# A change to a kernel

A Trainium2 kernel in Tile for eight cores. Each change is traced through the code before it is run; then its result is given, and at the end why.

## The inputs

From the reference program:

~~~python
kernel_name = 'mk_seq_postln_d1_jaxref_r8_1ed4a5'
~~~

The reference program's inputs, by name, type and shape, before any split over the cores:

~~~text
L0_attn_u: bfloat16 [32, 256, 128]
L0_attn_a_params: bfloat16 [64]
L0_attn_B_w: bfloat16 [128, 128]
L0_attn_C_w: bfloat16 [128, 128]
L0_attn_D: bfloat16 [128]
L0_ffn_router_w: bfloat16 [128, 8]
L0_ffn_router_b: bfloat16 [8]
L0_ffn_sw1: bfloat16 [128, 256]
L0_ffn_sb1: bfloat16 [256]
L0_ffn_sw2: bfloat16 [256, 128]
L0_ffn_sb2: bfloat16 [128]
L0_ffn_rw1: bfloat16 [8, 128, 256]
L0_ffn_rb1: bfloat16 [8, 256]
L0_ffn_rw2: bfloat16 [8, 256, 128]
L0_ffn_rb2: bfloat16 [8, 128]
~~~

## The kernel

This version passes the check below.

~~~python
import math
import ml_dtypes
import numpy as np
from concourse import bass, libnrt, mybir
BF = mybir.dt.bfloat16
F32 = mybir.dt.float32
ALU = mybir.AluOpType
ACTF = mybir.ActivationFunctionType
AX = mybir.AxisListType
ET = mybir.EngineType
NB = 4
S = 256
D = 128
H = 256
E = 8
EPS = 1e-5
ORDER = """
L1_0_0 L1_0_1 EVD2 EVD4 Z1 G_0_0 EV6 UC2 V2 UT3 SQ1 W2 ZT1 L1_0_2 UC3 VAR1 ST2 LG0 V3 G_0_1 MX0 L1_0_3 W3 GT2 G_0_2
L1_0_4 EXS0 G_0_3 EPS1 EO0_0_1 MK0 ST3 TANH0 G_0_4 POW1 L1_0_5 DEN0 Z2 REC0 G_0_5 L1_0_6 EXM0 DG1 ROT8 SQ2 ZS0 MKE0
L1_0_7 ZR0 ZT2 GT3 WT0 EV8 BC1 XW0_0_1 G_0_6 VAR2 L1_0_8 X1 G_0_7 WTT0 EPS2 WTC0 G_0_8 L1_1_0 POW2 Z3 WB0 G_1_0 LG1
L1_1_1 DG2 MX1 SQ3 L1_1_2 L1_1_3 EXS1 ZT3 MK1 ZI0 TANH1 G_1_1 VAR3 BC2 DEN1 EPS3 REC1 G_1_2 POW3 L1_1_8 EXM1 X2
EO0_2_3 G_1_3 MKE1 ZS1 DG3 L1_1_4 G_1_8 ZR1 XW0_2_3 L1_1_5 LG2 G_1_4 L2S0 MX2 L1_1_6 WT1 G_1_5 ADD0_2_3 EXS2 MK2
WTT1 BC3 TANH2 G_1_6 WTC1 DEN2 L1_1_7 WB1 REC2 ZI1 X3 G_1_7 L1_2_0 EXM2 L1_2_1 ZS2 MKE2 G_2_0 L2S1 ZR2 L1_2_2
HP0_6_7 WT2 HD0_4_5 G_2_1 WTT2 L1_2_3 ADD0_0_1 G_2_2 WTC2 L1_2_8 WB2 L2P0_4_5 G_2_3 L1_2_4 G_2_8 L1_2_5 EO2_0_1
G_2_4 G_2_5 L1_2_6 XW2_0_1 L1_2_7 G_2_6 L2P0_6_7 G_2_7 LG3 L1_3_8 BN0 L1_3_0 G_3_8 MX3 L1_3_1 AG0 EXS3 G_3_0 HD1_6_7
HP1_2_3 L1_3_2 G_3_1 L1_3_3 HD1_4_5 L2P1_6_7 TANH3 G_3_2 HD1_0_1 L2P1_4_5 G_3_3 DEN3 EO3_0_1 RS0 REC3 PW0 HD2_6_7
L2P1_2_3 HP2_2_3 EXM3 L2P1_0_1 NB0 ZS3 HD2_4_5 NO0 EO3_2_3 ZR3 BN1 L1_3_4 ZI2 MK3 G_3_4 L2P2_4_5 AG1 MKE3 RS1 WT3
ADD2_0_1 PW1 XW3_0_1 WTT3 L2S2 L2P2_6_7 XW3_2_3 L1_3_5 NO1 L1_3_6 G_3_5 L1_3_7 L2P2_2_3 WTC3 G_3_6 F0 EO3_4_5 G_3_7
BN2 EO3_6 TL AG2 ZI3 XW3_6 L2S3 ADD3_2_3 RS2 XW3_4_5 EO3_7 PW2 ADD3_0_1 XW3_7 ADD3_6 ADD3_4_5 NB2 ADD3_7 NO2 BN3 AG3
F1 RS3 NO3
"""
def input_shard_spec():
    return {"L0_attn_u": (("core_a", "core_b", "hbm"), None, None)}
def _hi_lo(x):
    hi = x.astype(ml_dtypes.bfloat16)
    lo = (x - hi.astype(np.float64)).astype(ml_dtypes.bfloat16)
    return hi, lo
def _constants():
    n = np.arange(128)
    k = np.arange(64)
    f = np.zeros((128, 128))
    f[:64] = np.sqrt(2 / 128) * np.cos(2 * np.pi * np.outer(k, n) / 128)
    f[64:] = -np.sqrt(2 / 128) * np.sin(2 * np.pi * np.outer(k, n) / 128)
    f[0] = np.sqrt(1 / 128)
    f[64] = np.sqrt(1 / 128) * (-1.0) ** n
    jf = np.concatenate([f[64:], -f[:64]], 0)
    ft = np.concatenate([f.T, jf.T], 1)
    sine = np.zeros((128, 128))
    sine[:63] = -2 * np.sin(2 * np.pi * np.outer(np.arange(1, 64), np.arange(128) % 64) / 128)
    shi, slo = _hi_lo(sine)
    ident = np.eye(128).astype(ml_dtypes.bfloat16)
    v = -np.ones(128) / np.sqrt(128)
    v[127] += 1
    refl = np.eye(128) - 2 * np.outer(v, v) / (v @ v)
    q = (np.eye(128) - 1 / 128) @ refl
    q[:, 127] = 0
    hz = refl.copy()
    hz[:, 127] = 0
    hhi, hlo = _hi_lo(hz)
    first = np.concatenate([shi, slo], 1)[:64]
    second = np.concatenate([*_hi_lo(ft), ident, *_hi_lo(q)], 1)
    third = np.concatenate([hhi, hlo, hz.T.astype(ml_dtypes.bfloat16)], 1)
    return [np.ascontiguousarray(a) for a in (first, second, third)]
def kernel(tc, ins, outs):
    nc = tc.nc
    consts = [nc.inline_tensor(a, name=f"const{i}") for i, a in enumerate(_constants())]
    with (
        tc.sbuf_pool(name="keep", bufs=1) as keep,
        tc.sbuf_pool(name="work", bufs=4) as work,
        tc.sbuf_pool(name="hid", bufs=19) as hid,
        tc.psum_pool(name="ph", bufs=3) as psh,
        tc.psum_pool(name="pz", bufs=2) as psz,
        tc.psum_pool(name="pm", bufs=3) as psm,
    ):
        widths = [2, 1, 1]
        every = [keep.tile([128, 8, 256 * w], BF, name=f"every{c}") for c, w in enumerate(widths)]
        mine = [keep.tile([128, w, 2, 128], BF, name=f"mine{c}") for c, w in enumerate(widths)]
        with tc.collective(
            replica_groups=[list(range(8))],
            shared_outs=[t[:] for t in every],
            sems=3,
        ) as cc:
            if True:
                _body(tc, nc, ins, consts, keep, work, hid, psh, psz, psm, every, mine, cc, outs[0])
def _body(tc, nc, ins, consts, keep, work, hid, psh, psz, psm, every, mine, cc, out):
    g = lambda k: ins[k]
    mm = nc.tensor.matmul
    def gm(o, lhsT, rhs, start, stop=True):
        mm(o, lhsT=lhsT, rhs=rhs, start=start, stop=stop, skip_group_check=True)
    def pm(shape, dt=F32):
        return psm.tile(shape, dt, tag="m", name="m")
    def ph_(shape, dt=F32):
        return psh.tile(shape, dt, tag="h", name="h")
    def pz(shape, dt=F32):
        return psz.tile(shape, dt, tag="z", name="z")
    def sb(shape, dt, name):
        return keep.tile(shape, dt, name=name)
    with tc.manual_schedule():
        tt = sb([128, S], F32, "tt")
        nc.gpsimd.iota(tt[:], pattern=[[1, S]], base=0, channel_multiplier=0, allow_small_or_imprecise_dtypes=True)
        cw_sb = sb([128, 128], BF, "cw_sb")
        nc.gpsimd.dma_start(out=cw_sb[:], in_=g("L0_attn_C_w")[:, :])
        c1 = sb([64, 256], BF, "c1")
        nc.sync.dma_start(out=c1[:], in_=consts[0][:, :])
        a_sb = sb([64, 1], BF, "a_sb")
        nc.sync.dma_start(out=a_sb[:], in_=g("L0_attn_a_params").rearrange("(p o) -> p o", o=1))
        b_sb = sb([128, 128], BF, "b_sb")
        nc.sync.dma_start(out=b_sb[:], in_=g("L0_attn_B_w")[:, :])
        c2 = sb([128, 896], BF, "c2")
        nc.sync.dma_start(out=c2[:, 0:640], in_=consts[1][:, 0:640])
        u = g("L0_attn_u")
        u_sb = [sb([128, 2, 2, 128], BF, f"u{c}") for c in range(2)]
        def load_u(c, eng=nc.sync):
            eng.dma_start(
                out=u_sb[c][:],
                in_=u[2 * c : 2 * c + 2].rearrange("b (p j) d -> p b (j d)", j=2),
            )
        load_u(0)
        nc.sync.dma_start(out=c2[:, 640:896], in_=consts[1][:, 640:896])
        d_sb = sb([128, 1], BF, "d_sb")
        nc.gpsimd.dma_start(out=d_sb[:], in_=g("L0_attn_D").rearrange("(p o) -> p o", o=1))
        load_u(1)
        c3 = sb([128, 384], BF, "c3")
        nc.sync.dma_start(out=c3[:], in_=consts[2][:, :])
        wraw = sb([128, 9, H], BF, "wraw")
        rwraw = sb([128, E], BF, "rwraw")
        w1t = sb([128, 9, H], BF, "w1t")
        rwt = sb([128, 2, E], BF, "rwt")
        warm = sb([128, 1], F32, "warm")
        nc.vector.memset(warm[:], 0.0)
        idle = sb([128, 512], BF, "idle")
        nc.vector.memset(idle[:], 0.0)
        half = sb([128, 4], F32, "half")
        nc.vector.memset(half[:, 0:2], 0.5)
        nc.vector.memset(half[:, 2:4], -0.5)
        epsv = sb([128, 1], F32, "epsv")
        nc.vector.memset(epsv[:], EPS)
        one = sb([128, 1], F32, "one")
        nc.vector.memset(one[:], 1.0)
        hpi = sb([128, 1], F32, "hpi")
        nc.vector.memset(hpi[:], math.pi / 2)
        ones = sb([128, 128], BF, "ones")
        nc.vector.memset(ones[:], 1.0 / 128)
        onesf = sb([128, 128], BF, "onesf")
        nc.vector.memset(onesf[:], 1.0)
        nc.vector.memset(rwt[:], 0.0)
        rmat = sb([128, 128], BF, "rmat")
        nc.vector.memset(rmat[:], 0.0)
        nc.scalar.activation(warm[:], warm[:], ACTF.Sin)
        nc.vector.tensor_scalar(tt[:], tt[:], -2.0 / math.pi, None, op0=ALU.mult)
        nc.sync.dma_start(out=wraw[:, 0:4], in_=g("L0_ffn_rw1")[0:4].rearrange("e d h -> d e h"))
        nc.sync.dma_start(out=wraw[:, 4:8], in_=g("L0_ffn_rw1")[4:8].rearrange("e d h -> d e h"))
        nc.sync.dma_start(out=wraw[:, 8], in_=g("L0_ffn_sw1")[:, :])
        nc.sync.dma_start(out=rwraw[:], in_=g("L0_ffn_router_w")[:, :])
        nc.sync.dma_start(out=w1t[127:128, 0:8], in_=g("L0_ffn_rb1").rearrange("(o e) h -> o e h", o=1))
        nc.sync.dma_start(out=w1t[127:128, 8], in_=g("L0_ffn_sb1").rearrange("(o h) -> o h", o=1))
        nc.sync.dma_start(out=rwt[127:128, 0], in_=g("L0_ffn_router_b").rearrange("(o h) -> o h", o=1))
        w2 = sb([128, 9, 2, 128], BF, "w2")
        nc.sync.dma_start(out=w2[:, 8], in_=g("L0_ffn_sw2").rearrange("(p j) d -> p j d", j=2))
        for h in range(2):
            es = slice(4 * h, 4 * h + 4)
            nc.sync.dma_start(out=w2[:, es], in_=g("L0_ffn_rw2")[es].rearrange("e (p j) d -> p e j d", j=2))
        nc.sync.dma_start(out=rmat[0:8, :], in_=g("L0_ffn_rb2")[:, :])
        nc.sync.dma_start(out=rmat[8:9, :], in_=g("L0_ffn_sb2").rearrange("(o h) -> o h", o=1))
        x1T = [sb([128, 2, 128], BF, f"x1T{b}") for b in range(NB)]
        wt = [sb([128, 2, 128], BF, f"wt{b}") for b in range(NB)]
        hhi, hlo, hr = (c3[:, 128 * i : 128 * i + 128] for i in range(3))
        fhi, flo = c2[:, 0:256], c2[:, 256:512]
        ident, qhi, qlo = (c2[:, 128 * i : 128 * i + 128] for i in range(4, 7))
        spin_ps = psz.tile([128, 512], F32, tag="z", name="z")
        def spin(n, w=512):
            for _ in range(n):
                gm(spin_ps[:, :w], idle[:, 0:128], idle[:, :w], True)
        uT = [sb([128, S], BF, f"uT{b}") for b in range(NB)]
        uT_ps = {}
        def load_uT(b, copy=True, pool=pm):
            t_ps = pool([128, 2, 128], BF)
            for j in range(2):
                nc.tensor.transpose(t_ps[:, j], u_sb[b // 2][:, b % 2, j], ident)
            uT_ps[b] = t_ps
            if copy:
                copy_uT(b)
        def copy_uT(b, eng=nc.scalar.copy):
            eng(uT[b][:].rearrange("d (p j) -> d j p", j=2), uT_ps[b][:])
        spin(5)
        om_ps = pm([128, 1])
        gm(om_ps[:], c1[:, 0:128], a_sb[:], True, False)
        gm(om_ps[:], c1[:, 128:256], a_sb[:], False)
        q, sg, at = (sb([128, 1], F32, n) for n in ("q", "sg", "at"))
        nc.vector.tensor_scalar(sg[:], om_ps[:], 0.0, 0.5, op0=ALU.is_ge, op1=ALU.subtract)
        nc.vector.tensor_scalar(q[:], om_ps[:], sg[:], 0.5, op0=ALU.mult, op1=ALU.add)
        nc.vector.reciprocal(q[:], q[:])
        spin(2)
        nc.scalar.activation(at[:], q[:], ACTF.Arctan, scale=-1.0, bias=one[:])
        nc.vector.tensor_scalar(at[:], at[:], math.pi / 4, sg[:], op0=ALU.add, op1=ALU.mult)
        fb_ps = pm([128, 256])
        gm(fb_ps[:], b_sb[:], fhi, True, False)
        gm(fb_ps[:], b_sb[:], flo, False)
        load_uT(0, False)
        load_uT(1, False, ph_)
        ct_ps = pm([128, 128])
        gm(ct_ps[:], cw_sb[:], qhi, True, False)
        gm(ct_ps[:], cw_sb[:], qlo, False)
        spin(1)
        fb = sb([128, 256], BF, "fb")
        cthi = sb([128, 128], BF, "cthi")
        ctlo = sb([128, 128], BF, "ctlo")
        mt = sb([128, 2, 128], BF, "mt")
        qf = sb([128, 128], F32, "qf")
        amat = sb([128, 128], BF, "amat")
        nt = sb([128, S], mybir.dt.int32, "nt")
        ph = sb([128, S], F32, "ph")
        ph2 = sb([128, S], F32, "ph2")
        cs = sb([128, 2, S], F32, "cs")
        nc.vector.tensor_scalar(nt[:], tt[:], at[:], None, op0=ALU.mult)
        nc.vector.scalar_tensor_tensor(ph[:], tt[:], at[:], nt[:], op0=ALU.mult, op1=ALU.subtract)
        nc.vector.scalar_tensor_tensor(ph2[:], ph[:], -1.0, ph[:], op0=ALU.mult, op1=ALU.max)
        nc.scalar.copy(fb[:], fb_ps[:])
        copy_uT(0)
        tp = 2 * math.pi * (1 - 2.0**-22)
        nc.scalar.activation(cs[:, 1], ph[:], ACTF.Sin, scale=tp)
        nc.scalar.activation(cs[:, 0], ph2[:], ACTF.Sin, scale=-tp, bias=hpi[:])
        nc.vector.tensor_copy(cthi[:], ct_ps[:])
        nc.gpsimd.tensor_tensor(qf[:], qhi, qlo, op=ALU.add)
        qd = sb([128, 128], F32, "qd")
        nc.gpsimd.tensor_tensor(qd[:], qf[:], d_sb[:].broadcast_to([128, 128]), op=ALU.mult)
        nc.gpsimd.tensor_tensor(amat[:], qd[:], qf[:], op=ALU.add)
        def preset(b):
            nc.gpsimd.memset(x1T[b][:], 1.0)
            nc.gpsimd.memset(wt[b][:], 0.0)
            nc.gpsimd.memset(wt[b][:, :, 8:9], 1.0)
        preset(0)
        def rotate(lo):
            n = min(2, 9 - lo)
            p = (pz if lo in (2, 4) else ph_)([128, 2, H])
            for t, w in enumerate((hhi, hlo)):
                gm(p[:, 0:n], w, wraw[:, lo : lo + n], t == 0, t == 1)
            st_[0]["rot", lo] = p
        def evac(lo, eng=nc.scalar.copy):
            n = min(2, 9 - lo)
            eng(w1t[0:127, lo : lo + n], st_[0]["rot", lo][0:127, 0:n])
        def rotate_router():
            p = ph_([128, E])
            gm(p[:], hhi, rwraw[:], True, False)
            gm(p[:], hlo, rwraw[:], False)
            nc.vector.tensor_copy(rwt[0:127, 0], p[0:127])
            nc.vector.tensor_tensor(rwt[0:127, 1], p[0:127], rwt[0:127, 0], op=ALU.subtract)
        st_ = [dict() for _ in range(NB)]
        def V(b):
            v_ps = pm([128, 2, S])
            for i in range(2):
                gm(v_ps[:, i], fb[:, 128 * i : 128 * i + 128], uT[b][:], i == 0)
            st_[b]["v"] = v_ps
        def W(b):
            w = work.tile([128, 2, S], F32, name="w")
            nc.vector.tensor_tensor(w[:], st_[b]["v"][:], cs[:], op=ALU.mult)
            st_[b]["w"] = w
        def ST(b):
            w = st_[b]["w"]
            st = work.tile([128, S], F32, name="st")
            nc.vector.tensor_tensor_scan(st[:], w[:, 0], w[:, 1], 0.0, op0=ALU.add, op1=ALU.add)
            st_[b]["st"] = st
        def GT(b):
            st = st_[b]["st"]
            gt = work.tile([128, 2, S], BF, name="gt")
            if b == 0:
                nc.gpsimd.tensor_tensor(gt[:, 1, 128:], st[:, 128:], cs[:, 1, 128:], op=ALU.mult)
                nc.vector.tensor_tensor(gt[:, 0], st[:], cs[:, 0], op=ALU.mult)
                nc.vector.tensor_tensor(gt[:, 1, :128], st[:, :128], cs[:, 1, :128], op=ALU.mult)
            else:
                nc.gpsimd.tensor_tensor(gt[:], st[:].unsqueeze(1).broadcast_to([128, 2, S]), cs[:], op=ALU.mult)
            st_[b]["gt"] = gt
        def Z(b):
            gt = st_[b]["gt"]
            zp = pm([128, 2, S])
            z = zp[:, 0]
            gm(z, amat[:], uT[b][:], True, False)
            gm(z, mt[:, 0], gt[:, 0], False, False)
            gm(z, mt[:, 1], gt[:, 1], False)
            st_[b].update(bc=zp[:, 1], zj=z.rearrange("d (p j) -> d j p", j=2))
        def SQ(b):
            sq = work.tile([128, 2, 128], BF, name="sq")
            nc.scalar.activation(sq[:], st_[b]["zj"], ACTF.Square)
            st_[b]["sq"] = sq
        def ZT(b):
            zt = work.tile([128, 2, 128], F32, name="zt")
            nc.scalar.copy(zt[:], st_[b]["zj"])
            st_[b]["zt"] = zt
        def VAR(b):
            bc, sq = st_[b]["bc"], st_[b]["sq"]
            for j in range(2):
                gm(bc[:, j : j + 1], sq[:, j], ones[:, 0:1], False)
        def EPS_(b):
            rs = work.tile([128, 2], F32, name="rs")
            nc.vector.tensor_scalar(rs[:], st_[b]["bc"][:, 0:2], EPS, None, op0=ALU.add)
            st_[b]["rs1"] = rs
        def POW(b):
            rs = st_[b]["rs1"]
            nc.gpsimd.tensor_tensor(rs[:], rs[:], half[:, 2:4], op=ALU.pow)
        def DG(b):
            dg = work.tile([128, 2, 128], BF, name="dg")
            nc.gpsimd.tensor_tensor(
                dg[:],
                ident.unsqueeze(1).broadcast_to([128, 2, 128]),
                st_[b]["rs1"][:].unsqueeze(2).broadcast_to([128, 2, 128]),
                op=ALU.mult,
            )
            st_[b]["dg"] = dg
        def BC(b):
            gm(st_[b]["bc"], onesf[:], st_[b]["dg"][:].rearrange("p j t -> p (j t)"), True)
        def X(b):
            sc = st_[b]["bc"][0:127].rearrange("d (j p) -> d j p", j=2)
            nc.vector.tensor_tensor(x1T[b][0:127], st_[b]["zt"][0:127], sc, op=ALU.mult)
        def ln1_first():
            bc, sq = st_[0]["bc"], st_[0]["sq"]
            gm(bc, ones[:], sq[:].rearrange("d j p -> d (j p)"), False)
            std = work.tile([128, 2, 128], F32, name="std")
            nc.scalar.activation(std[:], bc.rearrange("d (j p) -> d j p", j=2), ACTF.Abs_reciprocal_sqrt, bias=epsv[:])
            nc.scalar.activation(warm[:], std[:, 0, 0:1], ACTF.Gelu)
            nc.vector.tensor_tensor(x1T[0][0:127], st_[0]["zj"][0:127], std[0:127], op=ALU.mult)
        def LG(b):
            lg = pm([128, 2, E])
            for k in range(2):
                for t in range(2):
                    gm(lg[:, k], x1T[b][:, k], rwt[:, t], k == 0 and t == 0, t == 1)
            st_[b]["lg"] = lg
        def MX(b):
            m8 = work.tile([128, 2, 8], F32, name="m8")
            for k in range(2):
                nc.vector.max(m8[:, k], st_[b]["lg"][:, k])
            st_[b]["m8"] = m8
        def EXS(b):
            ex = work.tile([128, 2, E], F32, name="ex")
            nc.vector.tensor_tensor(
                ex[:], st_[b]["lg"][:], st_[b]["m8"][:, :, 0:1].broadcast_to([128, 2, E]), op=ALU.subtract
            )
            st_[b]["ex"] = ex
        def MK(b):
            mk = work.tile([128, 2, E], F32, name="mk")
            nc.vector.tensor_tensor(
                mk[:], st_[b]["lg"][:], st_[b]["m8"][:, :, 1:2].broadcast_to([128, 2, E]), op=ALU.is_ge
            )
            st_[b]["mk"] = mk
        def TANH(b):
            ex = st_[b]["ex"]
            nc.scalar.activation(ex[:], ex[:], ACTF.Tanh, scale=0.5)
        def DEN(b):
            den = work.tile([128, 2, E], F32, name="den")
            nc.vector.tensor_scalar(den[:], st_[b]["ex"][:], -1.0, 1.0, op0=ALU.mult, op1=ALU.add)
            st_[b]["den"] = den
        def REC(b):
            den = st_[b]["den"]
            nc.vector.reciprocal(den[:], den[:])
        def EXM(b):
            ex = st_[b]["ex"]
            nc.vector.scalar_tensor_tensor(ex[:], ex[:], 1.0, st_[b]["den"][:], op0=ALU.add, op1=ALU.mult)
        def ZS(b):
            zs = work.tile([128, 2], F32, name="zs")
            nc.vector.tensor_reduce(zs[:], st_[b]["ex"][:], axis=AX.X, op=ALU.add)
            st_[b]["zs"] = zs
        def MKE(b):
            mk = st_[b]["mk"]
            nc.vector.tensor_tensor(mk[:], mk[:], st_[b]["ex"][:], op=ALU.mult)
        def ZR(b):
            zs = st_[b]["zs"]
            nc.vector.reciprocal(zs[:], zs[:])
        def WT(b):
            nc.vector.tensor_tensor(
                wt[b][:, :, 0:8], st_[b]["mk"][:], st_[b]["zs"][:].unsqueeze(2).broadcast_to([128, 2, E]), op=ALU.mult
            )
        def WTT(b):
            wT_ps = pm([128, 2, 128], BF)
            for k in range(2):
                nc.tensor.transpose(wT_ps[:, k], wt[b][:, k], ident)
            st_[b]["wT_ps"] = wT_ps
        def WTC(b):
            wT = work.tile([128, 2, 128], BF, name="wT")
            nc.vector.tensor_copy(wT[:], st_[b]["wT_ps"][:])
            st_[b]["wT"] = wT
        def WB(b):
            wd = nc.dram_tensor(f"wd{b}", [8, 256], BF)
            nc.sync.dma_start(out=wd[:, :], in_=st_[b]["wT"][0:8].rearrange("e k t -> e (k t)"))
            wb = work.tile([128, 8, 256], BF, name="wb")
            nc.sync.dma_start(out=wb[:], in_=wd[:, :].unsqueeze(0).broadcast_to([128, 8, 256]))
            st_[b]["wb"] = wb
        def L1(b, e):
            p = ph_([128, 2, 256])
            we = w1t[:, e].rearrange("d (q j) -> d j q", j=2)
            for j in range(2):
                gm(p[:, j], we[:, j], x1T[b][:].rearrange("d j p -> d (j p)"), j == 0)
            st_[b]["hp", e] = p
        def G(b, e):
            p = st_[b]["hp", e]
            if e == 8:
                h = work.tile([128, 2, 256], BF, name="hs")
                st_[b]["hs"] = h
                dst = h[:]
            else:
                if ("h", e // 2) not in st_[b]:
                    st_[b]["h", e // 2] = hid.tile([128, 2, 2, 256], BF, name="h")
                dst = st_[b]["h", e // 2][:, e % 2]
            nc.scalar.activation(dst, p[:], ACTF.Gelu)
        def HW(b, es, eng):
            i, n = es[0] % 2, len(es)
            h = st_[b]["h", es[0] // 2][:, i : i + n]
            eng.tensor_tensor(
                h, h, st_[b]["wb"][:, es[0] : es[0] + n].unsqueeze(2).broadcast_to([128, n, 2, 256]), op=ALU.mult
            )
        def ZI(b):
            z2 = psz.tile([128, 2, 128], F32, tag="z", name="z")
            for k in range(2):
                gm(z2[:, k], x1T[b][:, k], hr, k == 0, False)
                gm(z2[:, k], st_[b]["wT"][:, k], rmat[:], False, False)
            st_[b]["z2"] = z2
        def l2(b, e, dst, first=False):
            h = st_[b]["hs"] if e == 8 else st_[b]["h", e // 2][:, e % 2]
            for k in range(2):
                for j in range(2):
                    gm(
                        dst[:, k],
                        h[:, j, 128 * k : 128 * k + 128],
                        w2[:, e, j],
                        first and k == 0 and j == 0,
                        j == 1,
                    )
        def L2(b, es):
            for e in es:
                l2(b, e, st_[b]["z2"])
        def EO(b, es):
            t = pm([128, 2, 2, 128])
            for i, e in enumerate(es):
                l2(b, e, t[:, i], first=i == 0)
            st_[b]["eo", es] = t
        def XW(b, es):
            n = len(es)
            xw = work.tile([128, 2, 2, 128], BF, name="xw")
            nc.vector.tensor_tensor(
                xw[:, :n],
                st_[b]["eo", es][:, :n],
                wt[b][:, :, es[0] : es[0] + n].rearrange("p k e -> p e k").unsqueeze(3).broadcast_to([128, n, 2, 128]),
                op=ALU.mult,
            )
            st_[b]["xw", es] = xw
        def ADD(b, es):
            for i in range(len(es)):
                gm(
                    st_[b]["z2"][:].rearrange("p k d -> p (k d)"),
                    ident,
                    st_[b]["xw", es][:, i].rearrange("p k d -> p (k d)"),
                    False,
                )
        def BN(b):
            st6 = work.tile([128, 2, 6], F32, name="st6")
            for k in range(2):
                nc.vector.bn_stats(st6[:, k], st_[b]["z2"][:, k])
            st_[b]["st6"] = st6
        def AG(b):
            mv = work.tile([128, 2, 2], F32, name="mv")
            for k in range(2):
                nc.vector.bn_aggr(mv[:, k], st_[b]["st6"][:, k])
            st_[b]["mv"] = mv
        def RS(b):
            rs = work.tile([128, 2], F32, name="rs2")
            if b == NB - 1:
                nc.scalar.activation(rs[:], st_[b]["mv"][:, :, 1], ACTF.Abs_reciprocal_sqrt, bias=epsv[:])
            else:
                nc.vector.tensor_scalar(rs[:], st_[b]["mv"][:, :, 1], EPS, None, op0=ALU.add)
            st_[b]["rs"] = rs
        def PW(b):
            rs = st_[b]["rs"]
            nc.gpsimd.tensor_tensor(rs[:], rs[:], half[:, 2:4], op=ALU.pow)
        def NB_(b):
            nb = work.tile([128, 2], F32, name="nb")
            nc.vector.scalar_tensor_tensor(
                nb[:], st_[b]["mv"][:, :, 0], -1.0, st_[b]["rs"][:], op0=ALU.mult, op1=ALU.mult
            )
            st_[b]["nb"] = nb
        def NO(b, act):
            o = mine[max(b - 1, 0)][:, b if b < 2 else 0]
            z2, mv, rs = st_[b]["z2"], st_[b]["mv"], st_[b]["rs"]
            for k in range(2):
                if act:
                    nc.scalar.activation(
                        o[:, k], z2[:, k], ACTF.Identity, scale=rs[:, k : k + 1], bias=st_[b]["nb"][:, k : k + 1]
                    )
                else:
                    nc.vector.tensor_scalar(
                        o[:, k], z2[:, k], mv[:, k, 0:1], rs[:, k : k + 1], op0=ALU.subtract, op1=ALU.mult
                    )
        def finish(c):
            w = mine[c].shape[1]
            b0 = (0, 2, 3)[c]
            src = mine[c][:].rearrange("p b k d -> p (b k d)")
            o = out.rearrange("(r b) (p j) d -> p r b (j d)", r=8, j=2)
            for arm in tc.SwitchCoreId([ET.Pool, ET.SP], n=128):
                rank = arm.logical % 8
                base = arm.logical - rank
                phys0 = libnrt.logical_to_physical_core_id(base, arm.node_id_4)
                pa0 = libnrt.PhysicalAddress.from_phys(phys0, node_id=arm.node_id_4)
                if rank == 0:
                    cc.wait_entry_barrier(synchronizes=[every[c][:]])
                    total = sum(
                        bin(libnrt.get_dma_mask_from_physical(libnrt.logical_to_physical_core_id(base + r, arm.node_id_4), phys0)).count("1")
                        for r in range(1, 8)
                    )
                    nc.sync.dma_start(out=o[:, 0, b0 : b0 + w], in_=src.rearrange("p (b x) -> p b x", b=w))
                    cc.wait_inc(cc.sems[c], total, acquire=[every[c][:]])
                    for b in range(w):
                        nc.sync.dma_start(
                            out=o[:, 1:8, b0 + b],
                            in_=every[c][:, 1:8].rearrange("p r (b x) -> p r b x", b=w)[:, :, b],
                        )
                else:
                    cc.remote_dma(
                        every[c][:, rank],
                        src,
                        remote_sem=cc.sems[c],
                        pid=pa0.pnc,
                        routing_id=pa0.rid,
                        dma_engine_mask=libnrt.get_dma_mask_from_physical(int(arm) % 128, phys0),
                    )
        V(0)
        for i in (1, 0):
            if i:
                st_[0]["w"] = work.tile([128, 2, S], F32, name="w")
            nc.vector.tensor_tensor(st_[0]["w"][:, i], st_[0]["v"][:, i], cs[:, i], op=ALU.mult)
            if i:
                nc.vector.tensor_tensor(ctlo[:], ct_ps[:], cthi[:], op=ALU.subtract)
        m_ps = pm([128, 2, 128])
        for i in range(2):
            fi = slice(128 * i, 128 * i + 128)
            gm(m_ps[:, i], fhi[:, fi], cthi[:], i == 0, False)
            gm(m_ps[:, i], flo[:, fi], cthi[:], False, False)
            gm(m_ps[:, i], fhi[:, fi], ctlo[:], False)
        copy_uT(1)
        V(1)
        load_uT(2, False, ph_)
        nc.scalar.activation(warm[:], cs[:, 0, 0:1], ACTF.Abs_reciprocal_sqrt, bias=epsv[:])
        nc.scalar.copy(mt[:], m_ps[:])
        rotate(0)
        rotate(2)
        ST(0)
        GT(0)
        for b in range(1, NB):
            preset(b)
        rotate(4)
        W(1)
        Z(0)
        SQ(0)
        evac(0)
        rotate(6)
        ST(1)
        GT(1)
        ln1_first()
        rotate_router()
        tail_warm = lambda: nc.scalar.activation(
            warm[:], st_[3]["hs"][:, 0, 0:1], ACTF.Abs_reciprocal_sqrt, bias=epsv[:]
        )
        simple = dict(
            V=V, W=W, ST=ST, GT=GT, Z=Z, SQ=SQ, ZT=ZT, VAR=VAR, EPS=EPS_, POW=POW, DG=DG, BC=BC, X=X, LG=LG, MX=MX,
            EXS=EXS, MK=MK, TANH=TANH, DEN=DEN, REC=REC, EXM=EXM, ZS=ZS, MKE=MKE, ZR=ZR, WT=WT, WTT=WTT, WTC=WTC,
            WB=WB, ZI=ZI, BN=BN, AG=AG, RS=RS, PW=PW, NB=NB_, UT=lambda b: load_uT(b, False), UC=copy_uT, UCD=lambda b: copy_uT(b, nc.vector.tensor_copy), ROT=rotate,
            EV=evac, EVD=lambda b: evac(b, nc.vector.tensor_copy), F=finish,
        )
        act_norm = {t[2:] for t in ORDER.split() if t.startswith("NB")}
        for t in ORDER.split():
            a = t.split("_")
            n = a[0].rstrip("0123456789")
            if a[0] in ("L1", "G"):
                (L1 if a[0] == "L1" else G)(int(a[1]), int(a[2]))
                continue
            if t == "TL":
                tail_warm()
                continue
            es = tuple(int(v) for v in a[1:])
            if a[0].startswith("L2S"):
                L2(int(a[0][3:]), (8,))
                continue
            if a[0].startswith("L2P"):
                L2(int(a[0][3:]), es)
                continue
            b = int(a[0][len(n) :])
            if n in ("HD", "HP"):
                HW(b, es, nc.vector if n == "HD" else nc.gpsimd)
            elif n in ("EO", "XW", "ADD"):
                dict(EO=EO, XW=XW, ADD=ADD)[n](b, es)
            elif n == "NO":
                NO(b, str(b) in act_norm)
            else:
                simple[n](b)
        finish(2)
~~~

## The check

Each version is built for the chip and then run in the instruction-level simulator with its race detector on. The run must end, and the outputs must be finite and agree with the reference within bounds. A version can fail by a data race, a semaphore race, a deadlock, NaN or inf, wrong values, a read of memory that it has not written, or a refusal by the build. The simulator fills memory that was never written with NaN and refuses most reads of bytes that still belong to an earlier tile. Tile gives a tile its slot at its first write; tiles of one tag take their slots in the order in which the code first writes them, while other ready work may be reordered; a deadlock over slots is found when the kernel is built.

## Change 1, to the kernel above

~~~diff
--- before.py
+++ after.py
@@ -15,19 +15,18 @@
 E = 8
 EPS = 1e-5
 ORDER = """
-L1_0_0 L1_0_1 EVD2 EVD4 Z1 G_0_0 EV6 UC2 V2 UT3 SQ1 W2 ZT1 L1_0_2 UC3 VAR1 ST2 LG0 V3 G_0_1 MX0 L1_0_3 W3 GT2 G_0_2
-L1_0_4 EXS0 G_0_3 EPS1 EO0_0_1 MK0 ST3 TANH0 G_0_4 POW1 L1_0_5 DEN0 Z2 REC0 G_0_5 L1_0_6 EXM0 DG1 ROT8 SQ2 ZS0 MKE0
-L1_0_7 ZR0 ZT2 GT3 WT0 EV8 BC1 XW0_0_1 G_0_6 VAR2 L1_0_8 X1 G_0_7 WTT0 EPS2 WTC0 G_0_8 L1_1_0 POW2 Z3 WB0 G_1_0 LG1
-L1_1_1 DG2 MX1 SQ3 L1_1_2 L1_1_3 EXS1 ZT3 MK1 ZI0 TANH1 G_1_1 VAR3 BC2 DEN1 EPS3 REC1 G_1_2 POW3 L1_1_8 EXM1 X2
-EO0_2_3 G_1_3 MKE1 ZS1 DG3 L1_1_4 G_1_8 ZR1 XW0_2_3 L1_1_5 LG2 G_1_4 L2S0 MX2 L1_1_6 WT1 G_1_5 ADD0_2_3 EXS2 MK2
-WTT1 BC3 TANH2 G_1_6 WTC1 DEN2 L1_1_7 WB1 REC2 ZI1 X3 G_1_7 L1_2_0 EXM2 L1_2_1 ZS2 MKE2 G_2_0 L2S1 ZR2 L1_2_2
-HP0_6_7 WT2 HD0_4_5 G_2_1 WTT2 L1_2_3 ADD0_0_1 G_2_2 WTC2 L1_2_8 WB2 L2P0_4_5 G_2_3 L1_2_4 G_2_8 L1_2_5 EO2_0_1
-G_2_4 G_2_5 L1_2_6 XW2_0_1 L1_2_7 G_2_6 L2P0_6_7 G_2_7 LG3 L1_3_8 BN0 L1_3_0 G_3_8 MX3 L1_3_1 AG0 EXS3 G_3_0 HD1_6_7
-HP1_2_3 L1_3_2 G_3_1 L1_3_3 HD1_4_5 L2P1_6_7 TANH3 G_3_2 HD1_0_1 L2P1_4_5 G_3_3 DEN3 EO3_0_1 RS0 REC3 PW0 HD2_6_7
-L2P1_2_3 HP2_2_3 EXM3 L2P1_0_1 NB0 ZS3 HD2_4_5 NO0 EO3_2_3 ZR3 BN1 L1_3_4 ZI2 MK3 G_3_4 L2P2_4_5 AG1 MKE3 RS1 WT3
-ADD2_0_1 PW1 XW3_0_1 WTT3 L2S2 L2P2_6_7 XW3_2_3 L1_3_5 NO1 L1_3_6 G_3_5 L1_3_7 L2P2_2_3 WTC3 G_3_6 F0 EO3_4_5 G_3_7
-BN2 EO3_6 TL AG2 ZI3 XW3_6 L2S3 ADD3_2_3 RS2 XW3_4_5 EO3_7 PW2 ADD3_0_1 XW3_7 ADD3_6 ADD3_4_5 NB2 ADD3_7 NO2 BN3 AG3
-F1 RS3 NO3
+UT3 L1_0_0 UCD2 LG0 UCD3 L1_0_1 EV8 MX0 G_0_0 V2 EXS0 Z1 MK0 EV4 W2 L1_0_2 SQ1 V3 ZT1 ST2 TANH0 EV6 VAR1 EPS1 DEN0 GT2
+W3 G_0_1 L1_0_3 G_0_2 REC0 L1_0_8 ST3 G_0_3 POW1 L1_0_4 EXM0 Z2 G_0_8 ZS0 MKE0 ZR0 L1_0_5 DG1 G_0_4 WT0 L1_0_6 WTT0
+G_0_5 GT3 L1_0_7 WTC0 BC1 SQ2 EO0_4_5 WB0 ZT2 X1 G_0_6 VAR2 L1_1_8 XW0_4_5 G_0_7 LG1 L1_1_0 ZI0 G_1_8 EPS2 MX1 L2S0
+POW2 EXS1 G_1_0 ADD0_4_5 MK1 Z3 TANH1 DG2 L1_1_1 DEN1 SQ3 L1_1_2 REC1 G_1_1 L1_1_3 EXM1 MKE1 BC2 ZS1 EO0_2_3 G_1_2 ZR1
+X2 G_1_3 L1_1_4 WT1 XW0_2_3 WTT1 L1_1_5 G_1_4 L1_1_6 WTC1 G_1_5 LG2 L1_1_7 WB1 MX2 ZI1 G_1_6 EXS2 L1_2_0 HD0_6_7
+HP0_0_1 TANH2 ADD0_2_3 G_1_7 L2S1 L1_2_1 DEN2 G_2_0 MK2 REC2 L2P0_6_7 EXM2 ZT3 ZS2 G_2_1 L1_2_2 MKE2 ZR2 VAR3 L1_2_3
+WT2 G_2_2 EPS3 WTT2 POW3 L1_2_4 WTC2 G_2_3 L2P0_0_1 WB2 G_2_4 DG3 L1_2_5 BN0 L1_2_6 G_2_5 L1_2_7 AG0 BC3 EO1_4_5 G_2_6
+RS0 X3 PW0 G_2_7 L1_2_8 XW1_4_5 L1_3_0 G_2_8 LG3 L1_3_1 HP1_6_7 MX3 G_3_0 ADD1_4_5 HD1_2_3 L1_3_2 G_3_1 L1_3_3 HD1_0_1
+L2P1_2_3 G_3_2 NB0 EXS3 G_3_3 L1_3_8 MK3 L2P1_0_1 G_3_8 L2P1_6_7 NO0 L1_3_4 BN1 TANH3 L1_3_5 HP2_0_1 G_3_4 L1_3_6 DEN3
+HD2_2_3 EO3_0_1 G_3_5 HD2_4_5 L1_3_7 G_3_6 EO3_4_5 AG1 G_3_7 REC3 EO3_6 RS1 EXM3 TL ZI2 HD2_6_7 PW1 L2P2_0_1 ZS3 MKE3
+L2P2_6_7 ZR3 NB1 WT3 XW3_0_1 L2S2 NO1 L2P2_2_3 XW3_6 L2P2_4_5 XW3_4_5 F0 EO3_7 BN2 WTT3 EO3_2_3 WTC3 AG2 XW3_7 ZI3
+ADD3_6 RS2 L2S3 XW3_2_3 PW2 ADD3_7 ADD3_0_1 ADD3_4_5 ADD3_2_3 NB2 NO2 BN3 AG3 F1 RS3 NO3
 """
 def input_shard_spec():
     return {"L0_attn_u": (("core_a", "core_b", "hbm"), None, None)}
@@ -239,12 +238,16 @@
         def evac(lo, eng=nc.scalar.copy):
             n = min(2, 9 - lo)
             eng(w1t[0:127, lo : lo + n], st_[0]["rot", lo][0:127, 0:n])
-        def rotate_router():
-            p = ph_([128, E])
-            gm(p[:], hhi, rwraw[:], True, False)
-            gm(p[:], hlo, rwraw[:], False)
-            nc.vector.tensor_copy(rwt[0:127, 0], p[0:127])
-            nc.vector.tensor_tensor(rwt[0:127, 1], p[0:127], rwt[0:127, 0], op=ALU.subtract)
+        def rotate_rest():
+            p = pm([128, 2, H])
+            for t, w in enumerate((hhi, hlo)):
+                gm(p[:, 0], w, wraw[:, 8], t == 0, t == 1)
+                gm(p[:, 1, 0:E], w, rwraw[:], False, t == 1)
+            st_[0]["rot", 8] = p
+        def copy_router():
+            p = st_[0]["rot", 8][0:127, 1, 0:E]
+            nc.vector.tensor_copy(rwt[0:127, 0], p)
+            nc.vector.tensor_tensor(rwt[0:127, 1], p, rwt[0:127, 0], op=ALU.subtract)
         st_ = [dict() for _ in range(NB)]
         def V(b):
             v_ps = pm([128, 2, S])
@@ -551,8 +554,10 @@
         rotate(6)
         ST(1)
         GT(1)
+        evac(2, nc.vector.tensor_copy)
+        rotate_rest()
         ln1_first()
-        rotate_router()
+        copy_router()
         tail_warm = lambda: nc.scalar.activation(
             warm[:], st_[3]["hs"][:, 0, 0:1], ACTF.Abs_reciprocal_sqrt, bias=epsv[:]
         )
~~~

### Trace

1. Hunks in order.
 - ORDER is replaced wholesale. It touches every tag of `ph` (3 slots), `pz` (2), `pm` (3) and `hid` (19), and every tag of `work` (4 per tag) but `std`. `ROT8`, `EVD2`, `EVD4`, `UC2` and `UC3` go; `UCD2`, `UCD3`, `EV4` and `NB1` come in; the choice of EO, HD and HP pairs changes.
 - `rotate_router` becomes `rotate_rest` (one `pm` tile, [128, 2, 256] F32, 2 KiB, one bank) and `copy_router` (DVE reads of columns 256 to 263).
 - The prologue gains `evac(2, nc.vector.tensor_copy)` and `rotate_rest()` before `ln1_first()`, with `copy_router()` after it.

2. Does the shared bank in `rotate_rest` accumulate correctly? The four matmuls are: hhi·wraw[8] with start True; hhi·rwraw with start False; hlo·wraw[8] False; hlo·rwraw False. The Trainium skill's PSUM page says the first clears the has_written bits of the whole bank on its quadrants, and a matmul without the flag overwrites where the bit is clear and adds where it is set. Columns 256 to 263 are therefore overwritten by the second matmul and added to by the fourth. Columns 0 to 255 are set by the first and added to by the third. No later start touches the bank. The sums equal the old ones.

3. Are the names and readers consistent? `st_[0]["rot", 8] = p` precedes `copy_router` and `EV8`. `evac(8)` has n = min(2, 1) = 1 and reads `p[0:127, 0:1]`, shape [127, 1, 256], matching `w1t[0:127, 8:9]`. `copy_router` reads `p[0:127, 1, 0:8]`, and its subtract has one PSUM tensor and one SBUF tensor, which VectorE may take. EV8 (ACT) and `copy_router` (DVE) read one bank. That would be a collision if unordered, but both go through the same tile, and Tile serialises any same-bank pair of two engines within a tensor.

4. Do w1t columns exist before each L1? evac(0) and evac(2) are in the prologue, covering 0 to 3. `EV8` precedes `L1_0_8`; `EV4` precedes `L1_0_4`; `EV6` precedes `L1_0_6`. `LG0` follows `copy_router`. `UCD2` parses to n = "UCD", which `simple` holds; it precedes V2 and Z2, and `UCD3` precedes V3 and Z3.

5. `pm` slots, counted in program order. Entering ORDER: zp0 is dead after `ln1_first`, and rot8 is live. UT3 makes 2 and LG0 makes 3 (rot8, uT3, lg0). UCD3 and EV8 free two. V2 and Z1 give lg0, v2, z1 = 3. MK0 and W2 free two; V3 then W3 come and go. Z2 gives z1, z2; WTT0 is the third and WTC0 frees it; EO0_4_5 is the third again. X1 and XW0_4_5 free two. LG1 makes 2 and MK1 frees it before Z3. EO0_2_3 gives z2, z3, eo = 3; X2 and XW0_2_3 release.
 Then z3 stays live with WTT1, LG2, WTT2 and EO1_4_5 one at a time (`WTC1`, `MK2`, `WTC2` come between), until X3. At the tail EO3_0_1, EO3_4_5 and EO3_6 make 3; their XWs all come before EO3_7. Then EO3_7, WTT3 and EO3_2_3 make 3. The count never reaches 4.

6. `ph` slots: at L1_0_0 live are uT2, rot6, hp00 = 3. UCD2 frees uT2 before L1_0_1 (rot6, hp00, hp01). G_0_0 precedes L1_0_2 (rot6, hp01, hp02). EV6 and G_0_1 precede L1_0_3. From there at most two or three are live; for example, before G_1_1 there are hp11 and hp12, and before G_3_4 there are hp34 and hp35. All 36 L1/G pairs occur, each G after its L1.

7. `pz`: spin and rot2 occupy two; rot4 takes the slot of spin, whose last matmul is early. evac(2) and EV4 free both before ZI0. ZI1 makes two. ZI2 follows NO0 and ZI3 follows NO1. This closes.

8. `work` tags: each has four tiles or fewer except xw. At the tail XW3_0_1, XW3_6, XW3_4_5 and XW3_7 fill four slots, and XW3_2_3 is the fifth. `ADD3_6` stands before it. Can DVE then block PE? ADD3_6 needs ZI3, which needs WTC3 (earlier on DVE) and the slot freed by NO1 on ACT. Even if XW3_2_3 had to wait for the slot of XW3_0_1, ADD3_7, ADD3_0_1 and ADD3_4_5 need nothing from it. No cycle forms. `hid` has 16 tiles for 19 slots.

9. Is each expert summed once, with its weight? Batch 0: 8, ADD 4,5 and 2,3, scaled 6,7 and 0,1. Batch 1: 8, ADD 4,5, scaled 2,3, 0,1 and 6,7. Batch 2: 8, scaled 0,1, 6,7, 2,3 and 4,5. Batch 3: 8, ADD 6, 7, 0,1, 4,5 and 2,3. No pair is both EO and HW, and each BN follows its last addend. Each HD/HP comes after its WB and both G calls, and before its L2P: for batch 2, `HD2_6_7` precedes `L2P2_6_7`.

10. Router and norm chains. Batch 2: MX2, EXS2, TANH2, DEN2, MK2, REC2, EXM2, ZS2, MKE2, ZR2, WT2; MK2 reads lg2 before it is freed. Batch 3: EXS3, MK3, TANH3, DEN3, REC3, EXM3, ZS3, MKE3, ZR3, WT3. LN1 for batch 3: SQ3, ZT3, VAR3, EPS3, POW3, DG3, BC3, X3. BC's start clears bits and not data, and zt is already copied anyway.

11. Does the new `NB1` agree with its consumer? `act_norm` becomes {0, 1, 2}, so NO1 runs on ACT with `st_[1]["nb"]`, written by NB1 after AG1, RS1 and PW1. NO3 stays on DVE. F0 follows NO0 and NO1, F1 follows NO2, and `finish(2)` follows NO3. `TL` comes after G_3_8, which writes `hs`, so its read is defined.

12. Weighing. Every slot is released earlier in the written order than the write that needs it, so the orders of all engines agree and no cycle appears. All readers have earlier writers, and the sums are unchanged. The riskiest new access is the router product in a bank shared with expert 8; `gm(p[:, 1, 0:E], w, rwraw[:], False, t == 1)` after the single start closes it. What remains is the tightness of three `pm` slots. The forecast is that it passes.

Verdict before the run: it passes the check (chance of passing: 90 in 100).

### Result

The version passed the check.

## Why change 1 passed

A near version deadlocked:

~~~text
concourse.bass_interp.DeadlockException: Deadlock detected!
Tile m_368 (needed by I-369, InstMatmult from kernel.py::89) is waiting for a slot of tag 'm' (without tag= or offset=, a tile's tag is its name) of pool 'pm' (bufs=3); all of that tag's slots are held by m_316, m_336, m_363.
If the tiles on a line above must be live at the same time, raise bufs= for their tag or give some of them another tag.
Core 0, ins I-370, InstMatmult from kernel.py::89 deadlocked waiting for instruction I-369, InstMatmult from kernel.py::89 to start in instruction I-370
[cut]
~~~

From that version to this one:

~~~diff
--- before.py
+++ after.py
@@ -16,17 +16,16 @@
 EPS = 1e-5
 ORDER = """
-L1_0_0 L1_0_1 UCD2 EVD4 Z1 G_0_0 EV6 V2 UT3 SQ1 W2 ZT1 L1_0_2 UC3 VAR1 ST2 LG0 V3 G_0_1 MX0 L1_0_3 W3 GT2 G_0_2
-L1_0_4 EXS0 G_0_3 EPS1 EO0_0_1 MK0 ST3 TANH0 G_0_4 POW1 L1_0_5 DEN0 Z2 REC0 G_0_5 L1_0_6 EXM0 DG1 SQ2 ZS0 MKE0
-L1_0_7 ZR0 ZT2 GT3 WT0 EV8 BC1 XW0_0_1 G_0_6 VAR2 L1_0_8 X1 G_0_7 WTT0 EPS2 WTC0 G_0_8 L1_1_0 POW2 Z3 WB0 G_1_0 LG1
-L1_1_1 DG2 MX1 SQ3 L1_1_2 L1_1_3 EXS1 ZT3 MK1 ZI0 TANH1 G_1_1 VAR3 BC2 DEN1 EPS3 REC1 G_1_2 POW3 L1_1_8 EXM1 X2
-EO0_2_3 G_1_3 MKE1 ZS1 DG3 L1_1_4 G_1_8 ZR1 XW0_2_3 L1_1_5 LG2 G_1_4 L2S0 MX2 L1_1_6 WT1 G_1_5 ADD0_2_3 EXS2 MK2
-WTT1 BC3 TANH2 G_1_6 WTC1 DEN2 L1_1_7 WB1 REC2 ZI1 X3 G_1_7 L1_2_0 EXM2 L1_2_1 ZS2 MKE2 G_2_0 L2S1 ZR2 L1_2_2
-HP0_6_7 WT2 HD0_4_5 G_2_1 WTT2 L1_2_3 ADD0_0_1 G_2_2 WTC2 L1_2_8 WB2 L2P0_4_5 G_2_3 L1_2_4 G_2_8 L1_2_5 EO2_0_1
-G_2_4 G_2_5 L1_2_6 XW2_0_1 L1_2_7 G_2_6 L2P0_6_7 G_2_7 LG3 L1_3_8 BN0 L1_3_0 G_3_8 MX3 L1_3_1 AG0 EXS3 G_3_0 HD1_6_7
-HP1_2_3 L1_3_2 G_3_1 L1_3_3 HD1_4_5 L2P1_6_7 TANH3 G_3_2 HD1_0_1 L2P1_4_5 G_3_3 DEN3 EO3_0_1 RS0 REC3 PW0 HD2_6_7
-L2P1_2_3 HP2_2_3 EXM3 L2P1_0_1 NB0 ZS3 HD2_4_5 NO0 EO3_2_3 ZR3 BN1 L1_3_4 ZI2 MK3 G_3_4 L2P2_4_5 AG1 MKE3 RS1 WT3
-ADD2_0_1 PW1 XW3_0_1 WTT3 L2S2 L2P2_6_7 XW3_2_3 L1_3_5 NO1 L1_3_6 G_3_5 L1_3_7 L2P2_2_3 WTC3 G_3_6 F0 EO3_4_5 G_3_7
-BN2 EO3_6 TL AG2 ZI3 XW3_6 L2S3 ADD3_2_3 RS2 XW3_4_5 EO3_7 PW2 ADD3_0_1 XW3_7 ADD3_6 ADD3_4_5 NB2 ADD3_7 NO2 BN3 AG3
-F1 RS3 NO3
+UT3 L1_0_0 UCD2 LG0 UCD3 L1_0_1 EV8 MX0 G_0_0 V2 EXS0 Z1 MK0 EV4 W2 L1_0_2 SQ1 V3 ZT1 ST2 TANH0 EV6 VAR1 EPS1 DEN0 GT2
+W3 G_0_1 L1_0_3 G_0_2 REC0 L1_0_8 ST3 G_0_3 POW1 L1_0_4 EXM0 Z2 G_0_8 ZS0 MKE0 ZR0 L1_0_5 DG1 G_0_4 WT0 L1_0_6 WTT0
+G_0_5 GT3 L1_0_7 WTC0 BC1 SQ2 EO0_4_5 WB0 ZT2 X1 G_0_6 VAR2 L1_1_8 XW0_4_5 G_0_7 LG1 L1_1_0 ZI0 G_1_8 EPS2 MX1 L2S0
+POW2 EXS1 G_1_0 ADD0_4_5 MK1 Z3 TANH1 DG2 L1_1_1 DEN1 SQ3 L1_1_2 REC1 G_1_1 L1_1_3 EXM1 MKE1 BC2 ZS1 EO0_2_3 G_1_2 ZR1
+X2 G_1_3 L1_1_4 WT1 XW0_2_3 WTT1 L1_1_5 G_1_4 L1_1_6 WTC1 G_1_5 LG2 L1_1_7 WB1 MX2 ZI1 G_1_6 EXS2 L1_2_0 HD0_6_7
+HP0_0_1 TANH2 ADD0_2_3 G_1_7 L2S1 L1_2_1 DEN2 G_2_0 MK2 REC2 L2P0_6_7 EXM2 ZT3 ZS2 G_2_1 L1_2_2 MKE2 ZR2 VAR3 L1_2_3
+WT2 G_2_2 EPS3 WTT2 POW3 L1_2_4 WTC2 G_2_3 L2P0_0_1 WB2 G_2_4 DG3 L1_2_5 BN0 L1_2_6 G_2_5 L1_2_7 AG0 BC3 EO1_4_5 G_2_6
+RS0 X3 PW0 G_2_7 L1_2_8 XW1_4_5 L1_3_0 G_2_8 LG3 L1_3_1 HP1_6_7 MX3 G_3_0 ADD1_4_5 HD1_2_3 L1_3_2 G_3_1 L1_3_3 HD1_0_1
+L2P1_2_3 G_3_2 NB0 EXS3 G_3_3 L1_3_8 MK3 L2P1_0_1 G_3_8 L2P1_6_7 NO0 L1_3_4 BN1 TANH3 L1_3_5 HP2_0_1 G_3_4 L1_3_6 DEN3
+HD2_2_3 EO3_0_1 G_3_5 HD2_4_5 L1_3_7 G_3_6 EO3_4_5 AG1 G_3_7 REC3 EO3_6 RS1 EXM3 TL ZI2 HD2_6_7 PW1 L2P2_0_1 ZS3 MKE3
+L2P2_6_7 ZR3 NB1 WT3 XW3_0_1 L2S2 NO1 L2P2_2_3 XW3_6 L2P2_4_5 XW3_4_5 F0 EO3_7 BN2 WTT3 EO3_2_3 WTC3 AG2 XW3_7 ZI3
+ADD3_6 RS2 L2S3 XW3_2_3 PW2 ADD3_7 ADD3_0_1 ADD3_4_5 ADD3_2_3 NB2 NO2 BN3 AG3 F1 RS3 NO3
 """
 def input_shard_spec():
~~~

What broke in the near version is the three slots of tag `m`, as its message says. `rotate_rest` takes its tile from `pm` before ORDER starts, and `EV8` is its last reader. The new ORDER reads `LG0 UCD3 L1_0_1 EV8 MX0 G_0_0 V2 EXS0 Z1 MK0 EV4 W2 L1_0_2 SQ1 V3`: `EV8` releases that tile before `V2`, and `MK0` releases the router logits before `W2` and `V3`. At `V3` only the tile of `Z1` need still be held.

In the near version `EV8` stands after `WT0`, so at `V3` the rotation tile, the tile of `Z1` (last read by `X1`) and the logits of `LG0` hold all three slots. These are m_316, m_336 and m_363, with m_368 the tile of `V3`: if each tile and each instruction takes one number, the four matmuls of `LG0` fill 364 to 367 and the two of `V3` are I-369 and I-370, and counting back through the printed lines puts `Z1` at 336 and `rotate_rest` at 316. The logits are last read by `MK0`, but the DVE order there is `MX0`, `W3`, `EXS0`, `EPS1`, `MK0`, and `W3` needs `V3`. `EV8` stands in the ACT order behind `G_0_3`, which needs `L1_0_3`, and `X1` needs `BC1`; both `L1_0_3` and `BC1` are queued on PE behind `V3`. So every holder waits for `V3`.

The message states the rule: the tile waits for a slot of a tag whose bufs=3 are all held. In the original kernel `rotate(8)` took its tile from `ph`, so the same `LG0 V3 MX0 W3` order needed just three `pm` tiles.

The trace in hindsight. The forecast was right. Step 5 decided it: its recount of the `pm` tiles holds, with rot8 released by `EV8` before `V2` and the logits by `MK0` before `V3`, so never more than three live. Step 12 names the shared-bank accumulation as the riskiest access; step 2 closes that, and the near run shows that the slots were the nearer danger. The pass settles the doubt left in step 12 over the three `pm` slots, in the build and simulator; a run on a chip is not run. No step rested on left-out lines.

To carry over. When a tile moves into a fully used pool, follow it to its last reader in the new instruction order, and check that no later writer of that tag waits for a release queued, on another engine, behind that writer's own consumer.
